# A change to a kernel

A Trainium2 kernel in raw Bass. Each change is traced through the code before it is run; then its result is given, and at the end why.

## The inputs

The reference program's inputs, by name, type and shape:

~~~text
L0_attn_x: float32 [4, 1024, 128]
L0_attn_Wq: float32 [128, 128]
L0_attn_bq: float32 [128]
L0_attn_Wk: float32 [128, 128]
L0_attn_bk: float32 [128]
L0_attn_Wv: float32 [128, 128]
L0_attn_bv: float32 [128]
L0_attn_Wo: float32 [128, 128]
L0_attn_bo: float32 [128]
L0_attn_rel_emb: float32 [32, 16]
L0_ffn_q_node_w: float32 [15, 128]
L0_ffn_q_node_b: float32 [15]
L0_ffn_q_w1: float32 [16, 128, 64]
L0_ffn_q_b1: float32 [16, 64]
L0_ffn_q_w2: float32 [16, 64, 128]
L0_ffn_q_b2: float32 [16, 128]
L0_ffn_k_node_w: float32 [15, 128]
L0_ffn_k_node_b: float32 [15]
L0_ffn_k_w1: float32 [16, 128, 64]
L0_ffn_k_b1: float32 [16, 64]
L0_ffn_k_w2: float32 [16, 64, 128]
L0_ffn_k_b2: float32 [16, 128]
L0_ffn_v_node_w: float32 [15, 128]
L0_ffn_v_node_b: float32 [15]
L0_ffn_v_w1: float32 [16, 128, 64]
L0_ffn_v_b1: float32 [16, 64]
L0_ffn_v_w2: float32 [16, 64, 128]
L0_ffn_v_b2: float32 [16, 128]
L1_attn_Wq: float32 [128, 128]
L1_attn_Wk: float32 [128, 128]
L1_attn_Wv: float32 [128, 128]
L1_ffn_W_r: float32 [128, 128]
L1_ffn_W_k: float32 [128, 128]
L1_ffn_W_v: float32 [128, 128]
L1_ffn_mu_r: float32 [128]
L1_ffn_mu_k: float32 [128]
~~~

## The kernel

This version passes the check below. Parts that the changes do not touch are left out, as marked.

~~~python
from contextlib import ExitStack
import concourse.bass as bass
from concourse import mybir
ALU = mybir.AluOpType
ACT = mybir.ActivationFunctionType
AXX = mybir.AxisListType.X
F32, F32R = mybir.dt.float32, mybir.dt.float32r
BF16 = mybir.dt.bfloat16
P = 128
B = 4
T = 1024
D = 128
HEADS = 16
HD = D // HEADS
NT = B * T // P
TPB = T // P
CH = 512
TPC = CH // P
CPB = T // CH
NCH = B * T // CH
# ... lines 21 to 24 left out
HSZ = PARTS * HD * T
# ... lines 26 to 31 left out
LEAVES = 16
NODES = 15
DEPTH = 4
LW = 64
FF = 3
HID = LEAVES * LW // P
# ... lines 38 to 47 left out
AHEAD = 4
# ... lines 49 to 62 left out
    def sem(self, name):
        return self.nc.alloc_semaphore(name=f"{self.tag}_{name}")
class Norm:
# ... lines 66 to 89 left out
    def refine(self, dve, j):
# ... lines 91 to 95 left out
        dve.reciprocal(r, self.root[:, u, :]).then_inc(self.inverted, 1)
# ... lines 97 to 118 left out
def project_heads(nc, m, g, w, hand, ins=None):
    first = ins is not None
# ... lines 121 to 129 left out
    if first:
        squares = ["L0_attn_Wq", "L0_attn_Wk", "L0_attn_Wv", "L0_attn_Wo", "L1_ffn_W_r", "L1_ffn_W_k", "L1_ffn_W_v"]
        wnat = m.sb("wnat", [P, 7, D])
        nodes_nat = m.sb("nodes_nat", [FF * NODES, D])
# ... lines 134 to 143 left out
    def everyone(name):
        a = ins[name]
# ... lines 146 to 148 left out
        return bass.AP(a.tensor, 0, [[0, P], [1, n]])
    def column(name):
        return ins[name].rearrange("(d o) -> d o", o=1)
    with nc.Block() as block:
        @block.sync
        def _(sp):
            def load_x(c):
                src = bass.AP(ins["L0_attn_x"].tensor, c * CH * D, [[D, P], [P * D, TPC], [1, D]])
                sp.dma_start(g["x"][:, c * TPC:(c + 1) * TPC, :], src).then_inc(x_loaded[c], 16)
            def opening():
                load_x(0)
                sp.dma_start(rel[:, :], ins["L0_attn_rel_emb"]).then_inc(rel_loaded, 16)
                sp.dma_start(onehot[:, :], ins["bucket_onehot"]).then_inc(rel_loaded, 16)
                for i in range(4):
                    sp.dma_start(wnat[:, i, :], ins[squares[i]]).then_inc(heads_loaded, 16)
                load_x(1)
                for i in range(4, 7):
                    sp.dma_start(wnat[:, i, :], ins[squares[i]]).then_inc(rest_loaded, 16)
                for f, n in enumerate("qkv"):
                    sp.dma_start(nodes_nat[f * NODES:(f + 1) * NODES, :], ins[f"L0_ffn_{n}_node_w"]).then_inc(rest_loaded, 16)
# ... lines 169 to 176 left out
                sp.dma_start(g["ebias"][:, :, :], bass.AP(g["erow_dram"].tensor, 1, [[1, P], [ERW, HEADS], [1, NEAR]])).then_inc(eb_loaded, 16)
                for f, nm in enumerate("qkv"):
                    sp.dma_start(g["node_b"][:, f * NODES:(f + 1) * NODES], everyone(f"L0_ffn_{nm}_node_b")).then_inc(later_loaded, 16)
                for i, name in enumerate(["L1_attn_Wq", "L1_attn_Wk", "L1_attn_Wv"]):
                    sp.dma_start(g["w_c"][:, i, :], ins[name]).then_inc(later_loaded, 16)
# ... lines 182 to 200 left out
        def _(dve):
# ... lines 202 to 217 left out
            def values(c):
# ... lines 219 to 221 left out
                if first:
                    bv = g["bv"][:, :]
                    bv = bass.AP(bv.tensor, bv.offset, [list(bv.ap[0]), [0, TPC], [HD, HEADS], [1, HD]])
# ... lines 225 to 227 left out
            if first:
                for t in (g["node_wT"], g["node_b"]):
                    dve.memset(t[:, FF * NODES:TREES * NODES], 0.0).then_inc(cleared, 1)
# ... lines 231 to 246 left out
        def _(pool):
            if first:
# ... lines 249 to 258 left out
                def choose(table, at, width, op, fill, base, step, down):
                    t = g["masks"][0:HALF, table, at:at + width]
                    pool.affine_select(out=t, in_=t, compare_op=op, fill=fill, base=base, pattern=[[step, width]],
# ... lines 262 to 293 left out
        def _(act):
# ... lines 295 to 299 left out
            def high(c, i):
# ... lines 301 to 303 left out
                out, src = hand.part(c, i, 0), psQK[c % 2][:, i, :]
                if first:
                    act.activation(out, src, ACT.Identity, bias=g["bias_qk"][:, i:i + 1]).then_inc(hi_ready, 1)
                else:
                    act.activation(out, src, ACT.Copy, scale=HEAD_SCALE if i == 0 else 1.0).then_inc(hi_ready, 1)
# ... lines 309 to 319 left out
            for k in range(NCH + 2):
# ... lines 321 to 328 left out
                if k == 0 and first:
                    act.wait_ge(rest_turned, 1)
                    act.activation(g["w_d"][:, :, :], psQK[1][:, 1, 0:3 * D].rearrange("p (i d) -> p i d", d=D), ACT.Copy).then_inc(rest_copied, 1)
                    act.activation(g["node_wT"][:, 0:FF * NODES], psQK[1][:, 1, 3 * D:3 * D + FF * NODES], ACT.Copy).then_inc(rest_copied, 1)
# ... lines 333 to 340 left out
        def _(pe):
# ... lines 342 to 370 left out
            if first:
# ... lines 372 to 374 left out
                pe.transpose(psQK[1][:, 1, 3 * D:3 * D + FF * NODES], nodes_nat[:, :], g["identf"][0:FF * NODES, 0:FF * NODES]).then_inc(rest_turned, 1)
# ... lines 376 to 392 left out
class Handed:
    SLOTS, STORES = 6, 2 * PARTS
    def __init__(self, m, g):
        self.g = g
        self.qS = [m.sb(f"qS{u}", [P, T], BF16) for u in range(self.SLOTS)]
        self.kS = [m.sb(f"kS{u}", [P, T], BF16) for u in range(self.SLOTS)]
# ... lines 399 to 405 left out
    def store_part(self, sp, b, part, i):
        dst, (start, step, count) = ((self.g["q_dram"], Q_PAIRS[part]), (self.g["k_dram"], K_PAIRS[part]))[i]
        src = self.parts[b % 2][:, i, part, :]
        sp.dma_start(bass.AP(dst.tensor, b * (PAIRS * P * T) + start * P * T, [[T, P], [step * P * T, count], [1, T]]),
                     bass.AP(src.tensor, src.offset, [list(src.ap[0]), [0, count], [1, T]])).then_inc(self.stored[b % 2], 16)
# ... lines 411 to 415 left out
    def load(self, sp, n):
        u = n % self.SLOTS
        at = (n // HEADS) * PAIRS * P * T + (n % HEADS) * HD * T
        for tile, src in ((self.qS[u], self.g["q_dram"]), (self.kS[u], self.g["k_dram"])):
            for r in (0, HALF):
                sp.dma_start(tile[r:r + PROWS, :], bass.AP(src.tensor, at, [[P * T, PAIRS], [T, HD], [1, T]])).then_inc(self.loaded[u], 16)
    def store_heads(self, sp, n):
        p = n % 2
        sp.dma_start(bass.AP(self.g["o_dram"].tensor, n * (VW * T), [[2 * P, 4], [T, VW], [1, 2 * P]]), self.g["oT"][:, p, :]).then_inc(self.o_stored[p], 16)
    def wait_heads(self, sp, b):
        for p in range(2):
            sp.wait_ge(self.o_stored[p], 16 * (b + 1) * HEADS // 2)
def load_shifts(sp, tile, mrow, done):
    for r in (PROWS, HALF + PROWS):
        sp.dma_start(tile[r:r + SHIFTS, :].rearrange("s (q w) -> s q w", w=P), mrow[:, :]).then_inc(done, 16)
def load_weights(sp, g, ins, f):
    nm = "qkv"[f]
    sp.dma_start(g["w1"][:, f, :].rearrange("d (l h) -> d l h", l=LEAVES), ins[f"L0_ffn_{nm}_w1"].rearrange("l d h -> d l h")).then_inc(g["w_loaded"][f], 16)
    sp.dma_start(g["w2"][:, f, :, :], ins[f"L0_ffn_{nm}_w2"].rearrange("(m l) h o -> (l h) m o", l=2)).then_inc(g["w_loaded"][f], 16)
def attend_causal(nc, m, g, hand, gather, ins):
    NG = HEADS * B
    BUFS = hand.SLOTS
    qS, kS, s_loaded, o_stored, oT = hand.qS, hand.kS, hand.loaded, hand.o_stored, g["oT"]
    PIECES = [[(0, 0, 512)], [(0, 512, 512)], [(1, 128, 512)], [(1, 640, 384), (7, 896, 128)], [(2, 256, 512)],
              [(2, 768, 256), (6, 768, 256)], [(3, 384, 512)], [(3, 896, 128), (5, 640, 384)], [(4, 512, 512)]]
    UNITS = len(PIECES)
    ORDER = [0, 1, 2, 3, ROWS, 4, 5, 6, 7, 8]
    MAXIMA = [(7,), (0, 6), (1, 5), (2, 4), (3,)]
    NM = len(MAXIMA)
    NEARS = [((0, 1), 2), ((7,), 3), ((6,), 5), ((2, 3), 6), ((5, 4), 8)]
    NEAR_FIRST = 4
    VALUES = [[(0, 0), (1, 0), (2, 0), (3, 0), (0, 1), (1, 1)], [(2, 1), (3, 1), (0, 2)],
              [(1, 2), (2, 2), (3, 2), (0, 3), (1, 3), (2, 3), (3, 4), (0, 4), (1, 4), (0, 5)],
              [(2, 4), (3, 3), (0, 6), (1, 5), (2, 5), (0, 7), (1, 6)]]
    ENDS = [(3, 3), (2, 5), (0, 7), (1, 6)]
    def place(kb, qb):
        for unit, pieces in enumerate(PIECES):
            at = unit * CH
            for of, first, count in pieces:
                if of == kb and first <= qb * P < first + count:
                    return at + qb * P - first
                at += count
        raise AssertionError((kb, qb))
    def near_width(kb):
        return min(NEAR, T - kb * P)
    probs = [m.sb(f"probs{p}", [P, UNITS * CH]) for p in range(2)]
    v_ones = [m.sb(f"v_ones{v}", [P, TPB, VW]) for v in range(3)]
    mx = m.sb("mx", [P, 2, TPB])
    nm = m.sb("nm", [P, 2, SHIFTS, TPB], BF16)
    mrow = [m.sb(f"mrow{p}", [SHIFTS * TPB, P], BF16) for p in range(2)]
    psM = [m.ps(f"psM{i}", [P, T]) for i in range(2)]
    psS = [m.ps(f"psS{i}", [P, CH]) for i in range(3)]
    psO = m.ps("psO", [P, CH])
    ring = Ring(ORDER, NG, psS)
    pool_ready = m.sem("pool_ready")
    r_loaded = [m.sem(f"r_loaded{u}") for u in range(BUFS)]
    maxima_done, max_taken, block_taken = m.sem("maxima_done"), m.sem("max_taken"), m.sem("block_taken")
    nm_hi, nm_ready = m.sem("nm_hi"), m.sem("nm_ready")
    slot_done, slot_taken = m.sem("slot_done"), m.sem("slot_taken")
    near_done, v_staged = m.sem("near_done"), m.sem("v_staged")
    pv_done, o_taken = m.sem("pv_done"), m.sem("o_taken")
    with nc.Block() as block:
        @block.sync
        def _(sp):
            def load_s(n):
                u = n % BUFS
                if n >= BUFS:
                    sp.wait_ge(slot_done, ring.index(n - BUFS, UNITS - 1) + 1)
                if n % HEADS == 0:
                    hand.wait_stored(sp, n // HEADS)
                hand.load(sp, n)
            def load_r(n):
                sp.wait_ge(slot_taken, ring.rows(n) + 1)
                load_shifts(sp, qS[n % BUFS], mrow[n % 2], r_loaded[n % BUFS])
            def store_o(n):
                sp.wait_ge(o_taken, n + 1)
                hand.store_heads(sp, n)
            for n in range(EARLY, 4):
                load_s(n)
            sp.wait_ge(hand.cleared, BUFS)
            load_r(0)
            for n in range(NG):
                if n + 4 < NG:
                    load_s(n + 4)
                hand.store_later(sp, n)
                if n >= 2:
                    store_o(n - 2)
                if n + 1 < NG:
                    load_r(n + 1)
                if n > HEADS and n % HEADS == 4:
                    hand.wait_heads(sp, n // HEADS - 1)
# ... lines 507 to 514 stand in the diff
                gather.load_inverse(sp, b)
            store_o(NG - 2)
            store_o(NG - 1)
        @block.vector
        def _(dve):
            for n in range(NG):
                p = n % 2
                for i, blocks in enumerate(MAXIMA):
                    dve.wait_ge(maxima_done, n * NM + i + 1)
                    at = 0
                    for qb in blocks:
                        if i == 0 and n >= 2:
                            dve.wait_ge(nm_ready, n - 1)
                        w = (qb + 1) * P
                        last = dve.tensor_reduce(mx[:, p, qb:qb + 1], psM[(n * NM + i) % 2][:, at:at + w], AXX, ALU.max, negate=True)
                        if qb != blocks[-1]:
                            last.then_inc(block_taken, 1)
                        at += w
                    last.then_inc(max_taken, 1)
            for b in range(B - 1):
                gather.reciprocal(dve, b)
        @block.gpsimd
        def _(pool):
            for v in v_ones:
                pool.memset(v[:, :, :], 0.0).then_inc(pool_ready, 1)
            pool.wait_ge(pool_ready, len(v_ones))
            for v in v_ones:
                pool.memset(v[:, :, HD:2 * HD], 1.0).then_inc(pool_ready, 1)
            pool.wait_ge(pool_ready, 2 * len(v_ones))
            def stage_v(n):
                if n >= 3:
                    pool.wait_ge(pv_done, n - 2)
                src = g["v_all"][:, n % HEADS, n // HEADS * TPB:(n // HEADS + 1) * TPB, :]
                pool.tensor_copy(v_ones[n % 3][:, :, 0:HD], src).then_inc(v_staged, 1)
            def minus_maxima(n):
                p = n % 2
                pool.wait_ge(max_taken, (n + 1) * NM)
                pool.wait_ge(block_taken, (n + 1) * (TPB - NM))
                if n >= 2:
                    pool.wait_ge(slot_done, ring.rows(n - 2) + 1)
                pool.tensor_copy(nm[:, p, 0, :], mx[:, p, :]).then_inc(nm_hi, 1)
                pool.wait_ge(nm_hi, n + 1)
                pool.tensor_tensor(nm[:, p, 1, :], mx[:, p, :], nm[:, p, 0, :], ALU.subtract).then_inc(nm_ready, 1)
            def weight(n, blocks):
                pr, eb, w = probs[n % 2][:, :], g["ebias"][:, n % HEADS, :], near_width(blocks[0])
                a = place(blocks[0], blocks[0])
                step = place(blocks[-1], blocks[-1]) - a
                at = bass.AP(pr.tensor, a, [list(pr.ap[0]), [step, len(blocks)], [1, w]])
                by = bass.AP(eb.tensor, eb.offset + NEAR - 1, [list(eb.ap[0]), [0, len(blocks)], [-1, w]])
                pool.tensor_tensor(at, at, by, ALU.mult).then_inc(near_done, 1)
            stage_v(0)
            minus_maxima(0)
            minus_maxima(1)
            for n in range(NG):
                for blocks, unit in NEARS:
                    pool.wait_ge(slot_taken, ring.index(n, unit) + 1)
                    weight(n, blocks)
                    if unit == NEARS[-2][1] and n + 2 < NG:
                        minus_maxima(n + 2)
                if n + 1 < NG:
                    stage_v(n + 1)
            for c in range(CAUSAL_TAIL):
                gather.divide(pool, c)
        @block.scalar
        def _(act):
            def take_rows(n):
                act.wait_ge(slot_done, ring.rows(n) + 1)
                if n >= 2:
                    act.wait_ge(r_loaded[(n - 2) % BUFS], ((n - 2) // BUFS + 1) * 32)
                act.activation(mrow[n % 2][:, :], ring.bank(ring.rows(n))[0:SHIFTS * TPB, 0:P], ACT.Copy).then_inc(slot_taken, 1)
            def take_o(n):
                act.wait_ge(pv_done, n + 1)
                if n >= 2:
                    act.wait_ge(o_stored[n % 2], (n // 2) * 16)
                act.activation(oT[:, n % 2, :], psO[:, 0:2 * P], ACT.Copy).then_inc(o_taken, 1)
            take_rows(0)
            for n in range(NG):
                for slot in ORDER:
                    if slot == ROWS:
                        if n + 1 < NG:
# ... lines 595 to 606 left out
        def _(pe):
# ... lines 608 to 613 left out
            def maxima(n, i):
                if n >= NG:
                    return
                u, k = n % BUFS, n * NM + i
# ... lines 618 to 670 left out
            def values(n, part):
# ... lines 672 to 681 left out
                for c, kb in VALUES[part]:
                    out = psO[c * VW:(c + 1) * VW, 0:2 * P]
                    far = place(kb, TPB - 1 - c)
                    if kb <= c:
                        a = place(kb, c)
                        last = pe.matmul(out.rearrange("p (q w) -> p q w", w=P), v[:, kb, :],
                                         bass.AP(pr.tensor, a, [list(pr.ap[0]), [far - a, 2], [1, P]]),
# ... lines 689 to 694 left out
            for i in range(NM):
                maxima(0, i)
            rows(0)
            for i in range(NM):
# ... lines 699 to 725 left out
def attend_full(nc, m, g, hand, gather):
    NG = HEADS * B
# ... lines 728 to 730 left out
    probs = [m.sb(f"probs{p}", [P, TPB, T]) for p in range(2)]
# ... lines 732 to 738 left out
    psM = [m.ps(f"psM{i}", [P, T]) for i in range(2)]
# ... lines 740 to 749 left out
    with nc.Block() as block:
        @block.sync
        def _(sp):
# ... lines 753 to 769 left out
            for n in range(NG):
# ... lines 771 to 777 left out
                if n > HEADS and n % HEADS == 4:
                    hand.wait_heads(sp, n // HEADS - 1)
                    gather.load_den(sp, n // HEADS - 1)
                if n > HEADS and n % HEADS == 6:
                    gather.load_num(sp, n // HEADS - 1)
            for b in range(B - 1):
                gather.store_inverse(sp, b)
            for b in range(B - 1):
                gather.load_inverse(sp, b)
# ... lines 787 to 789 left out
        def _(dve):
# ... lines 791 to 796 left out
            for b in range(B - 1):
                gather.reciprocal(dve, b)
        @block.gpsimd
        def _(pool):
# ... lines 801 to 816 left out
            def stage_v(n):
                if n >= 3:
                    pool.wait_ge(pv_done, n - 2)
                src = g["v_all"][:, n % HEADS, n // HEADS * TPB:(n // HEADS + 1) * TPB, :]
                pool.tensor_copy(v_ones[n % 3][:, :, 0:HD], src)
                pool.tensor_copy(v_only[n % 3][:, :, 0:HD], src).then_inc(v_staged, 1)
            minus_maxima(0)
            for n in range(NG):
# ... lines 825 to 827 left out
                for kb in range(TPB):
# ... lines 829 to 831 left out
                    if n == NG - 1 and kb in (3, 5):
                        gather.divide(pool, (kb - 3) // 2)
            for c in range(2, FULL_TAIL):
                gather.divide(pool, c)
# ... lines 836 to 866 left out
        def _(pe):
# ... lines 868 to 898 left out
            def values(n, kb):
# ... lines 900 to 910 left out
                elif kb == 0:
                    pe.wait_ge(near_done, (n + 1) * TPB)
                pr = probs[p][:, kb, :].rearrange("p (q w) -> p q w", w=P)
                for c in range(4):
# ... lines 915 to 920 left out
                    elif kb == 0:
# ... lines 922 to 988 left out
                values(n, kb - 6)
            for kb in range(2, TPB):
                values(n, kb)
class Gather:
    def __init__(self, m, g, att=None):
        self.g = g
        self.num, self.inv = g["qkT"][:, 0, :], g["qkT"][:, 1, :]
        self.den, self.rden = g["den"], g["rden"]
        self.den_loaded = [m.sem(f"den_loaded{b}") for b in range(B)]
        self.rden_stored = [m.sem(f"rden_stored{b}") for b in range(B)]
        self.num_loaded = [m.sem(f"num_loaded{b}") for b in range(B)]
        self.inv_loaded = [m.sem(f"inv_loaded{b}") for b in range(B)]
        self.rden_ready, self.att_ready = m.sem("rden_ready"), m.sem("att_ready")
        self.att = att
    def reciprocal(self, dve, b):
        dve.wait_ge(self.den_loaded[b], 16)
        dve.reciprocal(self.rden[:, b, :], self.den[:, b, :]).then_inc(self.rden_ready, 1)
    def divide(self, pool, c):
        b = c // CPB
        if c % CPB == 0:
            pool.wait_ge(self.num_loaded[b], 16)
            pool.wait_ge(self.inv_loaded[b], 16)
        at, step = (0, 2 * P) if c % CPB == 0 else ((TPC - 1) * 2 * P + P, -2 * P)
        num, inv = (bass.AP(t.tensor, t.offset + b * T + at, [list(t.ap[0]), [step, TPC], [1, P]]) for t in (self.num, self.inv))
        pool.tensor_tensor(self.att[:, c % AHEAD, :].rearrange("p (t w) -> p t w", w=P), num, inv, ALU.mult).then_inc(self.att_ready, 1)
    def load_den(self, sp, b):
        o = self.g["o_dram"].tensor
        sp.dma_start(self.den[:, b, :], bass.AP(o, (b * HEADS * VW + HD) * T, [[VW * T, HEADS], [P, TPB], [1, P]])).then_inc(self.den_loaded[b], 16)
    def load_num(self, sp, b):
        o = self.g["o_dram"].tensor
        sp.dma_start(self.num[:, b * T:(b + 1) * T], bass.AP(o, b * HEADS * VW * T, [[VW * T, HEADS], [T, HD], [1, T]])).then_inc(self.num_loaded[b], 16)
    def store_inverse(self, sp, b):
        r = self.g["r_dram"].tensor
        sp.wait_ge(self.rden_ready, b + 1)
        sp.dma_start(bass.AP(r, b * HEADS * T, [[P, P], [1, P]]), self.rden[:, b, :]).then_inc(self.rden_stored[b], 16)
    def load_inverse(self, sp, b):
        r = self.g["r_dram"].tensor
        sp.wait_ge(self.rden_stored[b], 16)
        sp.dma_start(self.inv[:, b * T:(b + 1) * T], bass.AP(r, b * HEADS * T, [[T, HEADS], [0, HD], [1, T]])).then_inc(self.inv_loaded[b], 16)
def route_trees(nc, m, g, hand, gather, ins):
    norm = Norm(m, g["x"])
    NN = TREES * NODES
    NH, NT_, NM, NP = 4, 3, 3, 3
    HALF_HID = HID // 2
    LAG = 3
    PER = FF * HID
    TILES = NCH * PER
    att = gather.att = m.sb("att", [P, AHEAD, CH])
    xnT = m.sb("xnT", [P, CH])
    limit = m.sb("limit", [P, NN])
    bits = m.sb("bits", [P, TPC, NN, 2], BF16)
    way = [m.sb(f"way{d}", [P, TPC * TREES, 2 ** (d + 1)], BF16) for d in range(1, DEPTH - 1)]
    sel = m.sb("sel", [P, TPC, SELROW], BF16)
    x_hi, x_lo = m.sb("x_hi", [P, 2, CH], F32R), m.sb("x_lo", [P, 2, CH], F32R)
    wp = [[[m.sb(f"w{f}{k + 1}{part}", [P, LEAVES * LW], F32R) for part in ("hi", "lo")] for k in range(2)] for f in range(FF)]
    hid_hi = [m.sb(f"hid_hi{i}", [P, CH], F32R) for i in range(NH)]
    hid_lo = [m.sb(f"hid_lo{i}", [P, CH], F32R) for i in range(NH)]
    chosen = [m.sb(f"chosen{i}", [P, HALF_HID, CH], BF16) for i in range(NM)]
    raw = [g["w_raw"][:, i, :].bitcast(F32) for i in range(2)]
    hid = [raw[0][:, 0:CH], raw[0][:, CH:2 * CH], raw[1][:, 0:CH]]
    early = g["v_tok"][:, :, :].rearrange("p t d -> p (t d)")
    b2f, b2d = (early[:, i * FF * D:(i + 1) * FF * D].rearrange("p (f d) -> p f d", f=FF) for i in range(2))
    b2s = early[:, 2 * FF * D:4 * FF * D].bitcast(BF16)[:, 0:PARTS * FF * D].rearrange("p (a f d) -> p a f d", a=PARTS, f=FF)
    selT = g["selT"][:, 0:2 * CH].rearrange("p (u c) -> p u c", u=2)
    vT = g["v_row"]
    psH = [m.ps(f"psH{i}", [P, CH]) for i in range(NP)]
    psO = [m.ps(f"psO{i}", [P, CH]) for i in range(2)]
    psV = m.ps("psV", [P, CH])
    bankA, bankB = m.ps("bankA", [P, CH]), m.ps("bankB", [P, CH])
    psY = bankA[:, :].rearrange("p (t d) -> p t d", t=TPC)
    psN = bankA[:, 0:TPC * NN].rearrange("p (t n) -> p t n", t=TPC)
    psL = bankB[:, 0:CH // 2].bitcast(BF16)
    projected, added, limit_ready = m.sem("projected"), m.sem("added"), m.sem("limit_ready")
    xnT_ready, high_ready, low_done = m.sem("xnT_ready"), m.sem("high_ready"), m.sem("low_done")
    noded, bits_ready, sel_ready = m.sem("noded"), m.sem("bits_ready"), m.sem("sel_ready")
    way_ready = [m.sem(f"way_ready{d}") for d in range(1, DEPTH - 1)]
    sel_turned, sel_taken = m.sem("sel_turned"), m.sem("sel_taken")
    w_loaded, sel_stored, columns_loaded = g["w_loaded"], g["sel_stored"], g["columns_loaded"]
    w_hi, w_lo, b2_cleared, b2_loaded = m.sem("w_hi"), m.sem("w_lo"), m.sem("b2_cleared"), m.sem("b2_loaded")
    b2_high, b2_low, b2p_done = m.sem("b2_high"), m.sem("b2_low"), m.sem("b2p_done")
# ... lines 1069 to 1074 stand in the diff
    with nc.Block() as block:
        @block.sync
        def _(sp):
            def store_sel(c):
                sp.wait_ge(sel_taken, c + 1)
                sp.dma_start(g["sel_dram"][:, c * CH:(c + 1) * CH], selT[0:FF * LEAVES, c % 2, :]).then_inc(sel_stored[c], 16)
            def load_chosen(d):
                if d >= NM:
                    sp.wait_ge(hid_ready, (d - NM + 1) * HALF_HID)
                k, f, i = d // (2 * FF), d // 2 % FF, d % 2 * HALF_HID
# ... lines 1085 to 1094 stand in the diff
                    sp.dma_start(b2f[r:r + LEAVES, i, :], ins[f"L0_ffn_{name}_b2"]).then_inc(b2_loaded, 16)
            with nc.allow_non_contiguous_dma(reason="columns of biases, once"):
                for f, nm in enumerate("qkv"):
# ... lines 1098 to 1103 stand in the diff
            load_chosen(1)
            gather.store_inverse(sp, B - 1)
            load_chosen(2)
            gather.load_inverse(sp, B - 1)
            for d in range(3, 2 * FF * NCH):
                load_chosen(d)
        @block.gpsimd
        def _(pool):
            def divide(c):
                if c >= AHEAD:
                    pool.wait_ge(projected, c - AHEAD + 1)
                gather.divide(pool, c)
            def low_part(c):
                pool.wait_ge(high_ready, c + 1)
                if c >= 2:
                    pool.wait_ge(hidden_done, (c - 1) * PER)
                pool.tensor_tensor(x_lo[:, c % 2, :], xnT[:, :], x_hi[:, c % 2, :].bitcast(F32), ALU.subtract).then_inc(low_done, 1)
            def split_weights(f, k):
                pool.wait_ge(w_loaded[f], 32)
                src = g["w1"][:, f, :] if k == 0 else g["w2"][:, f, :, :].rearrange("p m o -> p (m o)")
                hi, lo = wp[f][k]
                pool.tensor_copy(hi[:, :], src).then_inc(w_hi, 1)
                pool.wait_ge(w_hi, 2 * f + k + 1)
                pool.tensor_tensor(lo[:, :], src, hi[:, :].bitcast(F32), ALU.subtract).then_inc(w_lo, 1)
            def split_second_bias():
                pool.wait_ge(b2_loaded, 32 * FF)
                for i in range(PARTS):
                    src = b2f if i == 0 else b2d
                    pool.tensor_copy(b2s[:, i, :, :], src).then_inc(b2_high, 1)
                    pool.wait_ge(b2_high, i + 1)
                    if i < PARTS - 1:
                        pool.tensor_tensor(b2d, src, b2s[:, i, :, :], ALU.subtract).then_inc(b2_low, 1)
                        pool.wait_ge(b2_low, i + 1)
                pool.memset(g["b2p"][0:SELROW, 1, :, :], 0.0).then_inc(b2p_done, 1)
                for i, (rows, at, part) in enumerate(((slice(0, SELROW), 0, 0), (slice(SELROW, P), 0, 1), (slice(SELROW, P), 1, 2))):
                    pool.wait_ge(b2p_done, i + 1)
                    pool.tensor_copy(g["b2p"][rows, at, :, :], b2s[rows, part, :, :]).then_inc(b2p_done, 1)
# ... lines 1141 to 1154 stand in the diff
                    divide(c + 1)
        @block.vector
        def _(dve):
            def add(c):
                xs = g["x"][:, c * TPC:(c + 1) * TPC, :]
                dve.wait_ge(projected, c + 1)
                dve.tensor_tensor(xs, psY, xs, ALU.add).then_inc(added, 1)
                dve.wait_ge(added, c + 1)
                norm.statistics(dve, c)
            def compare(c):
                dve.wait_ge(noded, c + 1)
                if c >= 1:
                    dve.wait_ge(sel_ready, c)
                for side, op in ((1, ALU.is_ge), (0, ALU.is_lt)):
                    dve.tensor_tensor(bits[:, :, :, side], psN, limit[:, :].unsqueeze(1).to_broadcast([P, TPC, NN]), op).then_inc(bits_ready, 1)
            def descend(c):
                dve.wait_ge(bits_ready, 2 * c + 2)
                taken = bits[:, :, :, :]
                def turns(d):
                    return bass.AP(taken.tensor, taken.offset + 2 * (2 ** d - 1), [list(taken.ap[0]), [2 * NODES, TPC * TREES], [2, 2 ** d], [1, 2]])
                def reached(t, step, count):
                    return bass.AP(t.tensor, t.offset, [list(t.ap[0]), [step, TPC * TREES], [1, count], [0, 2]])
                def children(t):
                    return t.rearrange("p k (n s) -> p k n s", s=2)
                if c >= 1:
                    dve.wait_ge(way_ready[1], c)
                dve.tensor_tensor(children(way[0][:, :, :]), reached(taken, 2 * NODES, 2), turns(1), ALU.mult).then_inc(way_ready[0], 1)
                dve.wait_ge(way_ready[0], c + 1)
                if c >= 1:
                    dve.wait_ge(sel_ready, c)
                dve.tensor_tensor(children(way[1][:, :, :]), reached(way[0][:, :, :], 4, 4), turns(2), ALU.mult).then_inc(way_ready[1], 1)
                dve.wait_ge(way_ready[1], c + 1)
                if c >= 1:
                    dve.wait_ge(sel_turned, c)
                leaf = sel[:, :, :].rearrange("p t (f n s) -> p (t f) n s", f=TREES, s=2)
                dve.tensor_tensor(leaf, reached(way[1][:, :, :], 8, 8), turns(3), ALU.mult).then_inc(sel_ready, 1)
# ... lines 1191 to 1197 stand in the diff
                dve.wait_ge(hidden_done, n + 1)
                if n >= NT_:
                    dve.wait_ge(lo_ready, n - NT_ + 1)
                dve.scalar_tensor_tensor(hid[n % NT_], psH[n % NP][:, :], g["b1"][:, f, i:i + 1], chosen[d % NM][:, e, :],
                                         ALU.add, ALU.mult).then_inc(hid_ready, 1)
            def low(n):
                dve.wait_ge(hi_ready, n + 1)
                if n >= NH:
                    dve.wait_ge(used, n - NH + 1)
                dve.scalar_tensor_tensor(hid_lo[n % NH][:, :], hid[n % NT_], 0.0, hid_hi[n % NH][:, :].bitcast(F32),
# ... lines 1208 to 1217 stand in the diff
                if c < NCH:
                    if at == ADD_AT:
                        add(c)
                    if at == REFINE_AT:
                        norm.refine(dve, c)
                    if at == COMPARE_AT:
                        compare(c)
                    if at == COMPARE_AT + 1:
                        descend(c)
                if n < TILES:
                    choose(n)
                if n >= 1:
                    low(n - 1)
        @block.scalar
        def _(act):
            def turned(c):
                act.wait_ge(norm.xn_turned, c + 1)
                if c >= 1:
                    act.wait_ge(noded, c)
                    act.wait_ge(low_done, c)
                if c >= 2:
                    act.wait_ge(hidden_done, (c - 1) * PER)
                act.activation(xnT[:, :], bankB[:, :], ACT.Copy).then_inc(xnT_ready, 1)
                act.activation(x_hi[:, c % 2, :], bankB[:, :], ACT.Copy).then_inc(high_ready, 1)
            def selected(c):
                act.wait_ge(sel_turned, c + 1)
                if c >= 2:
                    act.wait_ge(used, (c - 1) * PER)
                    act.wait_ge(sel_stored[c - 2], 16)
                act.activation(selT[:, c % 2, :], psL, ACT.Copy).then_inc(sel_taken, 1)
            def take(o):
                k, f = o // FF, o % FF
                act.wait_ge(used, (o + 1) * HID)
                if f < FF - 1:
                    act.wait_ge(gather.att_ready, k // CPB * CPB + CPB)
                    act.activation(g["qkT"][:, f, k * CH:(k + 1) * CH], psO[o % 2][:, :], ACT.Copy).then_inc(out_taken, 1)
                else:
                    if k >= 1:
                        act.wait_ge(v_turned, k)
                    act.activation(vT, psO[o % 2][:, :], ACT.Copy).then_inc(out_taken, 1)
            def keep(k):
                act.wait_ge(v_turned, k + 1)
                if k == 0:
                    act.wait_ge(b2p_done, 4)
                act.activation(g["v_tok"][:, k * TPC:(k + 1) * TPC, :], psV[:, :].rearrange("p (t d) -> p t d", t=TPC), ACT.Copy).then_inc(v_taken, 1)
            act.activation(limit[:, :], g["node_b"][:, :], ACT.Copy, scale=-1.0).then_inc(limit_ready, 1)
            norm.take_root(act, 0)
            hand.wait_heads(act, B - 1)
            norm.apply(act, 0)
            turned(0)
            selected(0)
            for n in range(TILES):
                c, at = n // PER + 1, n % PER
                if c < NCH:
                    if at == ADD_AT + 1:
                        norm.take_root(act, c)
                    if at == REFINE_AT + 1:
                        norm.apply(act, c)
                    if at == TURN_AT + 1:
                        turned(c)
                    if at == SELECT_AT + 1:
                        selected(c)
                act.wait_ge(hid_ready, n + 1)
                if n >= NH:
                    act.wait_ge(used, n - NH + 1)
                act.activation(hid_hi[n % NH][:, :], hid[n % NT_], ACT.Relu).then_inc(hi_ready, 1)
                o, i = n // HID - 1, n % HID
                if o >= 0 and i == LAG + 1:
                    take(o)
                if o >= 1 and (o - 1) % FF == FF - 1 and i == 1:
                    keep((o - 1) // FF)
            take(NCH * FF - 1)
            keep(NCH - 1)
        @block.tensor
        def _(pe):
            def project(c):
                pe.wait_ge(gather.att_ready, c + 1)
                if c >= 1:
                    pe.wait_ge(bits_ready, 2 * c)
                for t in range(TPC):
# ... lines 1298 to 1350 left out
            def turn_values(k):
                pe.wait_ge(out_taken, k * FF + FF)
# ... lines 1353 to 1361 left out
            for n in range(TILES + LAG):
# ... lines 1363 to 1367 left out
                if o >= 0 and o % FF == FF - 1 and i == HID - 1 and n < TILES:
                    turn_values(o // FF)
# ... lines 1370 to 1380 left out
def attend_wide(nc, m, g):
# ... lines 1382 to 1386 left out
    k_hi, k_lo = ([m.sb(f"{name}{u}", [P, T], F32R) for u in range(2)] for name in ("k_hi", "k_lo"))
# ... lines 1388 to 1390 left out
    probs = [spare[i][:, 0:T] for i in range(2)]
    yT = spare[0][:, T:T + CH]
    mx, nmx, den, rden = (spare[1][:, T + i * NT:T + (i + 1) * NT] for i in range(4))
    psS = [m.ps(f"psS{i}", [P, T]) for i in range(2)]
# ... lines 1395 to 1403 left out
    def k_of(b):
        return g["qkT"][:, 1, b * T:(b + 1) * T]
    def v_of(j):
        return g["v_tok"][:, j * KHALF:(j + 1) * KHALF, :]
    with nc.Block() as block:
        @block.tensor
        def _(pe):
            def score(n):
# ... lines 1412 to 1414 left out
                elif n % GQ == 0:
# ... lines 1416 to 1472 left out
        def _(pool):
            def split(src, hi, lo, high, count, done):
                pool.tensor_copy(hi, src).then_inc(high, 1)
                pool.wait_ge(high, count)
                pool.tensor_tensor(lo, src, hi.bitcast(F32), ALU.subtract).then_inc(done, 1)
# ... lines 1478 to 1496 left out
        def _(dve):
            def first(src, hi, lo, high):
                dve.wait_ge(high, 1)
                dve.scalar_tensor_tensor(lo, src, 1.0, hi.bitcast(F32), ALU.mult, ALU.subtract).then_inc(qk_first, 1)
# ... lines 1501 to 1510 left out
            def finish(r):
                dve.wait_ge(exp_done, GQ * (r + 1))
                dve.reciprocal(rden[:, r * GQ:(r + 1) * GQ], den[:, r * GQ:(r + 1) * GQ]).then_inc(rden_ready, 1)
# ... lines 1514 to 1563 left out
def finish_layers(nc, m, g, hand, gather, out):
    norm = Norm(m, g["x"], 2)
    PAIRS_ALL = NCH // 2
    att = gather.att
    xT = m.sb("xT", [P, B, 1 + T])
# ... lines 1569 to 1584 left out
    with nc.Block() as block:
        @block.sync
        def _(sp):
            hand.wait_heads(sp, B - 1)
            gather.load_den(sp, B - 1)
            gather.load_num(sp, B - 1)
            gather.store_inverse(sp, B - 1)
            gather.load_inverse(sp, B - 1)
            for c in range(NCH):
                sp.wait_ge(out_ready, c + 1)
                dst = bass.AP(out.tensor, c * (CH * D), [[D, P], [P * D, TPC], [1, D]])
# ... lines 1596 to 1599 left out
        def _(pool):
            def divide(c):
                if c >= AHEAD:
                    pool.wait_ge(att_turned, c - AHEAD + 1)
                gather.divide(pool, c)
# ... lines 1605 to 1617 left out
            for c in range(FULL_TAIL, AHEAD):
                divide(c)
            for j in range(PAIRS_ALL + 1):
                for c in (2 * j + AHEAD, 2 * j + AHEAD + 1):
                    if c < NCH:
                        divide(c)
# ... lines 1624 to 1629 left out
        def _(dve):
# ... lines 1631 to 1647 left out
            gather.reciprocal(dve, B - 1)
# ... lines 1649 to 1661 left out
        def _(act):
# ... lines 1663 to 1677 left out
            for i in range(2):
                for side, by in enumerate((g["mu"], omm)):
                    act.activation(w_mix[:, i, side, :], g["w_d"][:, i, :], ACT.Copy, scale=by[:, i:i + 1]).then_inc(w_ready, 1)
# ... lines 1681 to 1700 left out
        def _(pe):
            def untransposed(c):
                pe.wait_ge(gather.att_ready, c + 1)
# ... lines 1704 to 1761 left out
def build(nc, ins, out, phases=99):
    ctx = ExitStack()
    with ctx:
        gm = Mem(nc, ctx, "g")
        g = {
# ... lines 1767 to 1771 left out
            "mu": gm.sb("mu", [P, 2]), "b1": gm.sb("b1", [P, FF, HID]),
            "tri": gm.sb("tri", [P, NEAR]), "masks": gm.sb("masks", [P, 2, MASKW], BF16),
            "q_dram": nc.dram_tensor("q_parts", [B, PAIRS, P, T], BF16, kind="Internal").ap(),
            "k_dram": nc.dram_tensor("k_parts", [B, PAIRS, P, T], BF16, kind="Internal").ap(),
            "o_dram": nc.dram_tensor("head_outputs", [B, HEADS, VW, T], F32, kind="Internal").ap(),
            "r_dram": nc.dram_tensor("reciprocals", [B, HEADS, T], F32, kind="Internal").ap(),
            "sel_dram": nc.dram_tensor("leaf_choice", [FF * LEAVES, B * T], BF16, kind="Internal").ap(),
            "erow_dram": nc.dram_tensor("bias_rows", [HEADS, ERW], F32, kind="Internal").ap(),
# ... lines 1780 to 1783 left out
        g["w_raw"] = gm.sb("w", [P, 2, 2 * FF * LEAVES * LW], BF16)
        g["w1"], g["w2"] = (g["w_raw"][:, i, :].bitcast(F32) for i in range(2))
        g["w1"] = g["w1"].rearrange("p (f c) -> p f c", f=FF)
        g["w2"] = g["w2"].rearrange("p (f m o) -> p f m o", f=FF, m=HID)
        g["b2p"] = gm.sb("b2p", [P, 2, FF, D], BF16)
        g["qkT"] = gm.sb("qkT", [P, 2, B * T])
        g["v_tok"] = gm.sb("v_tok", [P, NT, D])
        g["v_all"] = g["v_tok"][:, :, :].rearrange("p t d -> p (t d)").rearrange("p (h t e) -> p h t e", h=HEADS, e=HD)
        small = gm.sb("small", [P, B * T // 2])
# ... lines 1793 to 1797 left out
        with nc.cleanup_on_exit():
            with ExitStack() as one:
                m1 = Mem(nc, one, "one")
                g["ebias"] = m1.sb("ebias", [P, HEADS, NEAR])
                hand, gather = Handed(m1, g), Gather(m1, g)
                g["w_loaded"] = [m1.sem(f"w_loaded{f}") for f in range(FF)]
                g["sel_stored"] = [m1.sem(f"sel_stored{c}") for c in range(NCH)]
                g["columns_loaded"] = m1.sem("columns_loaded")
                phase("open", project_heads, g["w_a"], hand, ins)
                phase("heads1", attend_causal, hand, gather, ins)
            phase("trees", route_trees, hand, gather, ins)
            phase("wide", attend_wide)
        with nc.cleanup_on_exit(), ExitStack() as three:
            m3 = Mem(nc, three, "three")
            hand, gather = Handed(m3, g), Gather(m3, g, g["w_raw"][:, 0, :].bitcast(F32)[:, 0:AHEAD * CH].rearrange("p (u c) -> p u c", u=AHEAD))
            phase("proj3", project_heads, g["w_c"], hand)
            phase("heads3", attend_full, hand, gather)
            phase("finish", finish_layers, hand, gather, out)
# ... lines 1816 to 1832 left out
def kernel(**inputs):
# ... lines 1834 to 1838 left out
    arrays, ins = {}, {}
    for name in [*_INS, "bucket_onehot"]:
        a = bucket_onehot() if name == "bucket_onehot" else _np.ascontiguousarray(inputs[name])
        arrays[f"in_{name}"] = a
        ins[name] = nc.dram_tensor(f"in_{name}", a.shape, _mybir.dt.from_np(a.dtype), kind="ExternalInput").ap()
    out = nc.dram_tensor("out_x", (B, T, D), F32, kind="ExternalOutput").ap()
    build(nc, ins, out)
    r = _run(nc, [arrays], core_ids=[0])
    return r.results[0]["out_x"]
~~~

## The check

Each version is built for the chip and then run in the instruction-level simulator with its race detector on. The run must end, and the outputs must be finite and agree with the reference within bounds. A version can fail by a data race, a semaphore race, a deadlock, NaN or inf, wrong values, a read of memory that it has not written, or a refusal by the build. The simulator fills memory that was never written with NaN and refuses most reads of bytes that still belong to an earlier tile.

## Change 1, to the kernel above

~~~diff
--- before.py
+++ after.py
@@ -507,8 +507,8 @@
                     gather.load_den(sp, n // HEADS - 1)
                 if n > HEADS and n % HEADS == 6:
                     gather.load_num(sp, n // HEADS - 1)
-                if n >= NG - FF:
-                    load_weights(sp, g, ins, n - NG + FF)
+                if NG - 1 - FF <= n < NG - 1:
+                    load_weights(sp, g, ins, n - NG + 1 + FF)
             for b in range(B - 1):
                 gather.store_inverse(sp, b)
             for b in range(B - 1):
@@ -1069,6 +1069,7 @@
     hidden_done, hid_ready, hi_ready, lo_ready = m.sem("hidden_done"), m.sem("hid_ready"), m.sem("hi_ready"), m.sem("lo_ready")
     used, out_taken = m.sem("used"), m.sem("out_taken")
     chosen_loaded = [m.sem(f"chosen_loaded{i}") for i in range(NM)]
+    first_loaded = m.sem("first_loaded")
     v_turned, v_taken = m.sem("v_turned"), m.sem("v_taken")
     def where(n):
         return n // PER, n // HID % FF, n % HID
@@ -1085,10 +1086,12 @@
                 if d % (2 * FF) == 0:
                     store_sel(k)
                     sp.wait_ge(sel_stored[k], 16)
-                for side in range(2):
-                    src = bass.AP(g["sel_dram"].tensor, (f * LEAVES + 2 * i + side) * (B * T) + k * CH, [[0, LW], [2 * B * T, HALF_HID], [1, CH]])
-                    sp.dma_start(chosen[d % NM][side * LW:(side + 1) * LW, :, :], src).then_inc(chosen_loaded[d % NM], 16)
-            hand.wait_heads(sp, B - 1)
+                step = HALF_HID // 2 if d == 0 else HALF_HID
+                for e in range(0, HALF_HID, step):
+                    for side in range(2):
+                        src = bass.AP(g["sel_dram"].tensor, (f * LEAVES + 2 * (i + e) + side) * (B * T) + k * CH, [[0, LW], [2 * B * T, step], [1, CH]])
+                        sp.dma_start(chosen[d % NM][side * LW:(side + 1) * LW, e:e + step, :], src).then_inc(
+                            first_loaded if d == 0 and e == 0 else chosen_loaded[d % NM], 16)
             sp.wait_ge(b2_cleared, 1)
             for i, name in enumerate("qkv"):
                 for r in (i * LEAVES, SELROW + i * LEAVES):
@@ -1098,6 +1101,7 @@
                     sp.dma_start(g["b1"][:, f, :], ins[f"L0_ffn_{nm}_b1"].rearrange("(m l) h -> (l h) m", l=2)).then_inc(columns_loaded, 16)
                 for i, name in enumerate(["L1_ffn_mu_r", "L1_ffn_mu_k"]):
                     sp.dma_start(g["mu"][:, i:i + 1], ins[name].rearrange("(d o) -> d o", o=1)).then_inc(columns_loaded, 16)
+            hand.wait_heads(sp, B - 1)
             gather.load_den(sp, B - 1)
             gather.load_num(sp, B - 1)
             load_chosen(0)
@@ -1141,14 +1145,13 @@
                 pool.wait_ge(b2p_done, 4)
             pool.memset(b2f, 0.0).then_inc(b2_cleared, 1)
             divide(0)
-            split_weights(0, 0)
-            split_weights(0, 1)
+            for f, k in ((0, 0), (0, 1), (1, 0)):
+                split_weights(f, k)
             low_part(0)
+            divide(1)
             split_second_bias()
-            divide(1)
-            for f in range(1, FF):
-                for k in range(2):
-                    split_weights(f, k)
+            for f, k in ((1, 1), (2, 0), (2, 1)):
+                split_weights(f, k)
             for c in range(1, NCH):
                 low_part(c)
                 if c + 1 < NCH:
@@ -1191,7 +1194,9 @@
             def choose(n):
                 k, f, i = where(n)
                 d, e = n // HALF_HID, n % HALF_HID
-                if e == 0:
+                if n == 0:
+                    dve.wait_ge(first_loaded, 32)
+                elif e == 0 or n == HALF_HID // 2:
                     dve.wait_ge(chosen_loaded[d % NM], (d // NM + 1) * 32)
                 if n == NT_ - 1:
                     dve.wait_ge(w_lo, 2)
@@ -1208,10 +1213,10 @@
                                          ALU.max, ALU.subtract).then_inc(lo_ready, 1)
             add(0)
             norm.refine(dve, 0)
-            gather.reciprocal(dve, B - 1)
             dve.wait_ge(limit_ready, 1)
             compare(0)
             descend(0)
+            gather.reciprocal(dve, B - 1)
             dve.wait_ge(columns_loaded, 16 * (FF + 2))
             for n in range(TILES + 1):
                 c, at = n // PER + 1, n % PER
~~~

### Trace

1. Hunks in order.
 - Causal SP loop: `load_weights` moves from n = 61..63 to n = 60..62. It touches `g["w1"]`, `g["w2"]` and `w_loaded`.
 - New semaphore `first_loaded`.
 - `load_chosen`: for d = 0 the two DMAs become four. The first pair signals `first_loaded`, and `hand.wait_heads(sp, B - 1)` leaves this place.
 - `hand.wait_heads` returns after the bias column loads, before `load_den`.
 - Pool: `split_weights(1, 0)` now precedes `low_part(0)`, and `divide(1)` precedes `split_second_bias`.
 - DVE `choose`: n = 0 waits on `first_loaded`, and n = 2 waits on `chosen_loaded[0]`.
 - DVE: `gather.reciprocal(dve, B - 1)` moves after `descend(0)`.

2. Weight loads. NG = 16 * 4 = 64 and FF = 3, so `NG - 1 - FF <= n < NG - 1` gives n = 60, 61, 62. The index `n - NG + 1 + FF` = n - 60 gives 0, 1, 2. Each f is loaded exactly once, with two DMAs of 16 on `w_loaded[f]`, which matches `pool.wait_ge(w_loaded[f], 32)`. Does anything in this block use the destination? `w_raw` is its own allocation, `gm.sb("w", ...)`, and the printed causal code names it nowhere else. The old loads already ran in this block beside heads still in flight. No other access to `w_raw` is printed there.

3. The four DMAs of d = 0. HID = 16 * 64 / 128 = 8, HALF_HID = 4, step = 2, so e takes 0 and 2.
 - The destination is `chosen[0][side * 64:(side + 1) * 64, e:e + 2, :]`, shape [64, 2, 512]. The source is [[0, 64], [2 * B * T, 2], [1, 512]], the same shape.
 - The source row is `f * LEAVES + 2 * (i + e) + side`. For e = 2 and side = 1 it starts at row 5 and the next is 7, which are what the old DMA gave at its positions 2 and 3.
 - For d = 1, step = 4, so e = 0 only, and the address equals the old one.
 - The four destinations are disjoint, and all four read `sel_dram` after `sp.wait_ge(sel_stored[k], 16)`. The repeated partition is in the source only, which the Trainium skill's DMA page permits.

4. Semaphore values for `chosen`. For d = 0, `first_loaded` gets 2 * 16 = 32 and `chosen_loaded[0]` gets 32 from the e = 2 pair. For d = 3 it reaches 64, and for d = 6, 96. The wait is `(d // NM + 1) * 32`: 32, 64, 96. The totals agree.

5. Which reads do these waits cover? In `choose`:
 - n = 0 waits `first_loaded` at 32 and reads e = 0.
 - n = 1 has e = 1, neither branch fires, and the first pair wrote that position.
 - n = 2 has `n == HALF_HID // 2`, d = 0, so it waits `chosen_loaded[0]` at 32 and reads e = 2. n = 3 follows on the same engine.
 - n = 4 has e = 0 and d = 1, and waits `chosen_loaded[1]` at 32. n = 12 has d = 3, waiting for 64.

 Could part of d = 3's increments meet the wait for 32? SP issues d = 3 only after `sp.wait_ge(hid_ready, (d - NM + 1) * HALF_HID)` = 4, so `choose(3)` is complete and the wait for 32 at n = 2 is past. The skill's warning about two DMAs sharing one semaphore applies to partial counts. Here 32 is the full sum of the pair, so both have landed. That same wait orders the overwrite of `chosen[0]` after its four reads.

6. `wait_heads` moved down. What now runs ahead of it? The b2 loads write `b2f` in `v_tok`, and the columns write `g["b1"]` and `g["mu"]`, separate allocations. The pending head stores read `oT` and write `o_dram`. The b2 loads keep `sp.wait_ge(b2_cleared, 1)` after Pool's memset. `load_den` and `load_num`, the readers of `o_dram`, still follow the wait. ACT has its own `hand.wait_heads(act, B - 1)` before `norm.apply`, untouched. The `o_dram` order therefore holds.

7. Does the moved wait create a cycle? SP waits for `b2_cleared`, and Pool gives that at its memset, before `divide(0)`. SP then waits for head stores issued in the previous block, which need nothing from this one.

8. Pool order. `split_weights` runs (0,0), (0,1), (1,0), (1,1), (2,0), (2,1). The wait `2 * f + k + 1` gives 1, 2, 3, 4, 5, 6, in step with the increments. `w_lo` still counts in the same order, so `dve.wait_ge(w_lo, 2)` at n = 2 still means both halves of f = 0. `hid` overwrites `raw[0]` columns 0..1023 and `raw[1]` columns 0..511, which lie within f = 0's 1024 columns. Later splits read columns from 1024 up. The f = 0 splits are issued before everything moved, so the place of the f = 1 and f = 2 splits relative to `hid` exposes no bytes.

9. `split_weights(1, 0)` before `low_part(0)`: it waits `w_loaded[1]` at 32, from DMAs issued at n = 61 in the earlier block. `divide(1)` needs `num_loaded[0]` and `inv_loaded[0]`, both issued in the causal block, and writes slot 1 of `att` for the first time. `att_ready` goes 1, 2 as before. `split_second_bias` needs `b2_loaded` 96 = 6 * 16, which SP issues without needing Pool beyond the memset. `keep(0)` still waits `b2p_done` 4 before overwriting `v_tok`. The Pool chain ends.

10. The reciprocal after `descend(0)`. Could DVE and SP block each other? SP issues `load_den(B - 1)` and `load_num` before `load_chosen(0)`, so `den_loaded[3]` arrives without DVE. `load_chosen(0)` waits `sel_taken`, which follows from `sel_ready` in `descend(0)`, now issued earlier. `load_chosen(1)` has d < NM, so no `hid_ready` wait. `store_inverse(B - 1)` waits `rden_ready` 4: three from the causal block plus this one, and DVE reaches it before its tile loop. No cycle.

11. Does the later reciprocal lose an ordering on bytes? It reads `den[:, 3, :]` and writes `rden[:, 3, :]`. Previously it preceded `sel_ready`, so it was ordered ahead of ACT's write of `selT`; now it is not. The question is whether `den` or `rden` shares bytes with `selT`. The lines carving `small`, 1793 to 1797, are left out. `rden` is read by `store_inverse` after `load_chosen(1)`, thus after `selected(0)`, in the old order too, so an overlap of slot 0 there would have spoiled the passing version. For `den` no printed line shows an overlap. `den`, `rden`, `selT` and `v_row` are 512 fp32 columns each, and `small` has 2048, enough for all four separately. No fault is shown.

12. Remaining check: `choose` reads only `chosen`, `psH`, `g["b1"]`; `columns_loaded` at 80 = 5 * 16 is still waited before the loop. One more semaphore is allocated; the total cannot be formed from the printed lines.

13. Weighing: no printed line shows a failure. The riskiest new access is the read of `chosen[0]` at n = 2 from the second pair, closed by `elif e == 0 or n == HALF_HID // 2` with its wait for 32. The residual doubt is the hidden layout of `den` against `selT`, which would be a data race. The forecast is a pass.

Verdict before the run: it passes the check (chance of passing: 86 in 100).

### Result

The version passed the check.

## Why change 1 passed

A near version failed with a semaphore race:

~~~text
SemaphoreRace: DVE (I-12208) waits for semaphore $178 trees_chosen_loaded0 >= 32, which can be met by SP (I-11912) (incremented it to 16), SP (I-11913) (incremented it to 32) and also by SP (I-11914) (incremented it to 48), SP (I-11915) (incremented it to 64): on hardware the wait may pass after either.
~~~

From that version to this one:

~~~diff
--- before.py
+++ after.py
@@ -1070,4 +1070,5 @@
     used, out_taken = m.sem("used"), m.sem("out_taken")
     chosen_loaded = [m.sem(f"chosen_loaded{i}") for i in range(NM)]
+    first_loaded = m.sem("first_loaded")
     v_turned, v_taken = m.sem("v_turned"), m.sem("v_taken")
     def where(n):
@@ -1090,5 +1091,6 @@
                     for side in range(2):
                         src = bass.AP(g["sel_dram"].tensor, (f * LEAVES + 2 * (i + e) + side) * (B * T) + k * CH, [[0, LW], [2 * B * T, step], [1, CH]])
-                        sp.dma_start(chosen[d % NM][side * LW:(side + 1) * LW, e:e + step, :], src).then_inc(chosen_loaded[d % NM], 16)
+                        sp.dma_start(chosen[d % NM][side * LW:(side + 1) * LW, e:e + step, :], src).then_inc(
+                            first_loaded if d == 0 and e == 0 else chosen_loaded[d % NM], 16)
             sp.wait_ge(b2_cleared, 1)
             for i, name in enumerate("qkv"):
@@ -1193,8 +1195,8 @@
                 k, f, i = where(n)
                 d, e = n // HALF_HID, n % HALF_HID
-                if d == 0:
-                    dve.wait_ge(chosen_loaded[0], 32 if e < HALF_HID // 2 else 64)
-                elif e == 0:
-                    dve.wait_ge(chosen_loaded[d % NM], (d // NM + 1) * 32 + (32 if d % NM == 0 else 0))
+                if n == 0:
+                    dve.wait_ge(first_loaded, 32)
+                elif e == 0 or n == HALF_HID // 2:
+                    dve.wait_ge(chosen_loaded[d % NM], (d // NM + 1) * 32)
                 if n == NT_ - 1:
                     dve.wait_ge(w_lo, 2)
~~~

The easiest place to break was the early start on `chosen[0]`. Four DMAs now fill it for d = 0, and `choose(0)` may begin once the e = 0 pair has landed.

The near version put all four on `chosen_loaded[0]` and waited for 32. The message shows I-11912 and I-11913 taking it to 16 and 32, and I-11914 and I-11915 to 48 and 64. Nothing orders the pairs, so increments of the second could meet the wait meant for the first.

The rule, stated by the message and the Trainium skill's DMA page: DMAs in flight together on one semaphore can fill each other's count, so a partial count does not say which have landed.

Here `first_loaded if d == 0 and e == 0 else chosen_loaded[d % NM]` separates the pairs. `dve.wait_ge(first_loaded, 32)` is the first pair's whole sum, 2 * 16. At n = 2, `(d // NM + 1) * 32` is 32, the whole sum of the second pair. The d = 3 loads cannot supply it, since SP first waits `hid_ready` at 4, after `choose(3)`. In the kernel before the change both DMAs of a load were waited for at their full 32.

On a chip. No chip run of this version is shown, and a pass in the simulator leaves that open.

The trace in hindsight. The forecast was right. Steps 4 and 5 decided it: each pair was counted on its own semaphore, and the d = 3 increments were placed behind `hid_ready` 4. The recounted numbers hold: 32, 64 and 96 for `chosen_loaded[0]`, 96 for `b2_loaded`, 80 for `columns_loaded`. Step 11 rested on the left-out carving of `small`; the run reported no race on `den` or `selT`, which settles that doubt for the simulator. The semaphore total left open in step 12 is settled by the build, which accepted one more.

To carry over. When a load is split so that its reader can start on the first part, check that each part in flight has its own semaphore, or that the wait counts every increment that is ordered neither after the wait nor after the increments it counts.
